# A change to a kernel

A Trainium2 kernel in raw Bass. Each change is traced through the code before it is run; then its result is given, and at the end why.

## The inputs

The reference program's inputs, by name, type and shape:

~~~text
x: float32 [8, 384, 32, 32]
L0_conv_qkvo_w: float32 [1536, 384, 1, 1]
L0_conv_qkvo_b: float32 [1536]
L0_conv_lepe_w: float32 [384, 1, 5, 5]
L0_conv_lepe_b: float32 [384]
L0_conv_proj_w: float32 [384, 384, 1, 1]
L0_conv_proj_b: float32 [384]
L1_conv_x_proj_weight: float32 [4, 44, 384]
L1_conv_dt_projs_weight: float32 [4, 384, 12]
L1_conv_dt_projs_bias: float32 [4, 384]
L1_conv_A_logs: float32 [1536, 16]
L1_conv_Ds: float32 [1536]
L1_conv_ln_weight: float32 [384]
L1_conv_ln_bias: float32 [384]
L2_conv_offset: float32 [48, 2]
L3_conv_wq: float32 [192, 384]
L3_conv_bq: float32 [192]
L3_conv_wk: float32 [192, 384]
L3_conv_bk: float32 [192]
L3_conv_wv: float32 [384, 384]
L3_conv_bv: float32 [384]
L3_conv_w_proj: float32 [384, 384]
L3_conv_b_proj: float32 [384]
L3_conv_bn_gamma: float32 [384]
L3_conv_bn_beta: float32 [384]
L3_conv_bn_mean: float32 [384]
L3_conv_bn_var: float32 [384]
L3_conv_w_se1: float32 [96, 384]
L3_conv_b_se1: float32 [96]
L3_conv_w_se2: float32 [384, 96]
L3_conv_b_se2: float32 [384]
~~~

## The kernel

This version passes the check below. Parts that the changes do not touch are left out, as marked.

~~~python
import numpy as np
import concourse.bass as bass
from concourse import mybir
from contextlib import ExitStack
F32 = mybir.dt.float32
ACT = mybir.ActivationFunctionType
ALU = mybir.AluOpType
AX = mybir.AxisListType
B, C, HH, WW = 8, 384, 32, 32
L = HH * WW
P = 128
NC = C // P
LB = L // P
# ... lines 14 to 27 stand in the diff
QC3 = QK3 // 2
SE = C // 4
# ... lines 30 to 36 left out
DIRS = [(1, 0), (1, 1), (0, 0), (0, 1)]
def schedule(attention, scans):
    before = {}
    def put(u, *ev):
        before.setdefault(u, []).append(ev)
    per = STEPS1 // K
    for run in range(STEPS1 // GN_):
        u = GN_ * run + GN_ + LAG
        put(u, "y", run)
        if run >= 2 * per // GN_ - NC and run < 2 * per // GN_:
            put(u, "m", run - (2 * per // GN_ - NC))
    for k in range(1, K):
        for hf in range(2):
            put(per * k - 22 + 3 * hf, "x", k, hf)
        for c in range(NC):
            u = per * k - 6 + GN_ * c
            put(u, "d", k, 2 * c)
# ... lines 54 to 75 stand in the diff
def slot_used(i):
    k, n = i // N, i % N
    return STEPS1 // K * k + NC * GN_ * (n // GN_) + (NC - 1) * GN_ + n % GN_ + 1
# ... lines 79 to 81 left out
    def at(self, img, n):
        return img * self.per + (n + 1)
def build(nc, t):
    ctx = ExitStack()
    with ctx:
        def sb(name, cols, parts=P):
            return ctx.enter_context(nc.sbuf_tensor(name, [parts, cols], F32))
        signals = []
        def sem(name, per):
            s = Signal(ctx.enter_context(nc.semaphore(name)), per)
            if per:
                signals.append(s)
            return s
        ident = sb("ident", P)
# ... lines 96 to 101 left out
        w_dt = sb("w_dt", C)
        derived = sb("derived", 32)
        half_neg = sb("half_neg", 8)
        gn_t = sb("gn_t", 96)
# ... lines 106 to 108 left out
        X = sb("X", NC * L)
        R_ = sb("R", 47 * 1024)
        gn0_t = sb("gn0_t", 40)
        ps = ctx.enter_context(nc.psum_tensor("ps", [P, 8, HALF], F32))
        ga = group_avg[:, :].rearrange("p (a b m) -> p a b m", a=NC, b=NC)
        X3 = X[:, :].rearrange("p (c l) -> p c l", c=NC)
        def reg(at, words):
            return R_[:, at:at + words]
        def vec(name, c):
            i = VEC[name] * NC + c
            return vecs[:, i:i + 1]
        def banks(b):
            return ps[:, b:b + 2, :].rearrange("p b n -> p (b n)")
        K1 = 1024
        def chunks(at):
            return reg(at, NC * L).rearrange("p (c l) -> p c l", c=NC)
        def blocks(at):
# ... lines 126 to 134 stand in the diff
        wo0 = weights(12 * K1, C)
        wp0 = weights(12 * K1 + NC * C, C)
        gate0 = [reg((40 + i) * K1, K1) for i in range(2)]
        res = chunks(42 * K1)
        vpad = reg(45 * K1, 36 * 36)
        U, ysum, dt, dtu = chunks(16 * K1), blocks(19 * K1), chunks(22 * K1), chunks(25 * K1)
# ... lines 141 to 146 stand in the diff
        xn2 = chunks(16 * K1)
        rows2 = reg(19 * K1, 3 * K1).rearrange("p (j s) -> p j s", s=32)
        mid2 = reg(22 * K1, 3 * K1).rearrange("p (g m) -> p g m", m=P)
        out2 = reg(25 * K1, 3 * K1).rearrange("p (j s) -> p j s", s=32)
# ... lines 151 to 161 left out
        wg3 = weights(6 * K1, C)
        at3 = 28 * K1 + (POS + PG) * P
        wq3, wk3 = weights(at3, QK3), weights(at3 + NC * QK3, QK3)
        wv3, wp3 = weights(at3 + 2 * NC * QK3, C), weights(at3 + NC * (2 * QK3 + C), C)
# ... lines 166 to 172 stand in the diff
        cst3 = derived[:, 9:12]
        qb3 = derived[:, 12:14]
        tmp_d = derived[:, 14:20]
        c_in = sem("consts_loaded", 0)
# ... lines 177 to 203 left out
        qk_ps = sem("qk_projected", 6)
# ... lines 205 to 223 stand in the diff
        xd_ps = sem("xproj_in_psum", 2 * K)
        xd_sb = sem("xproj_evacuated", 2 * K)
        bc_st = sem("bc_rows_stored", 32 * K)
        bc_ld = [sem(f"bc_rows_loaded{i}", 16 * len(range(i, K * N, SLOTS))) for i in range(SLOTS)]
        dt_ps = sem("dt_in_psum", 2 * K * NC)
        dt_abs = sem("dt_abs_read", 2 * K * NC)
# ... lines 230 to 236 left out
        a_sb = sem("decay_ready", STEPS1)
        b_sb = sem("drive_ready", STEPS1)
        h_sb = sem("state_ready", STEPS1)
# ... lines 240 to 289 left out
        def _(sp):
            for s in signals:
                sp.sem_inc(s.h, 1)
# ... lines 293 to 299 stand in the diff
                    src = t["offset"][q * PG:(q + 1) * PG, :].rearrange("g d -> (g d)")
                    sp.dma_start(R_[32 * q:32 * q + 32, 64:64 + 2 * PG],
                                 src[None, :].to_broadcast([32, 2 * PG])).then_inc(c_in.h, 16)
                src = t["offset"].rearrange("g d -> (g d)")
                sp.dma_start(R_[:, 96:96 + 2 * POS], src[None, :].to_broadcast([P, 2 * POS])).then_inc(c_in.h, 16)
# ... lines 305 to 310 left out
            def scans(img):
                for k in range(K):
                    at = 64 * (k % 2)
                    sp.wait_ge(dt_ps.h, dt_ps.at(img, 2 * NC * max(k - 1, 0)))
                    sp.dma_start(w_dt[at + 32:at + 32 + R, :], t["w_dt"][:, k * C:(k + 1) * C]).then_inc(wd_in.h, 16)
# ... lines 316 to 350 left out
                sp.dma_start(xn0, img3(t["x"], img)).then_inc(xb_in.h, 16)
# ... lines 352 to 358 stand in the diff
                sp.wait_ge(y3_ps.h, y3_ps.at(img, 0))
                before_attention(img + 1)
                scans(img)
# ... lines 362 to 372 left out
        def _(pe):
            def group_mean(src, col):
                for m in range(NC):
                    near = [a for a in range(NC) if abs(a - m) < 2]
                    for a in near:
                        mm = pe.matmul(ps[:, 7, col + m:col + m + 1], ga[:, a, m, :], src[:, a:a + 1],
# ... lines 379 to 397 left out
            def turn_blocks(bank, src):
                for b in range(LB):
                    mm = pe.matmul(ps[:, bank + b // 4, (b % 4) * P:(b % 4 + 1) * P], src(b), ident[:, :],
                                   start=True, stop=True, is_transpose=True)
                return mm
            def before_attention(img, norm=None):
# ... lines 404 to 409 left out
                for i in range(6):
                    if i >= 2:
                        pe.wait_ge(qk_sb.h, qk_sb.at(img, i - 1))
                    project(banks(2 * (i % 2)), w0a[:, :, i * P:(i + 1) * P], rows_of(xa0)).then_inc(qk_ps.h, 1)
# ... lines 414 to 417 left out
                for b in range(LB):
                    if b >= 2:
                        pe.wait_ge(vt_sb.h, vt_sb.at(img, b - 1))
                    for c in range(NC):
# ... lines 422 to 473 stand in the diff
                turn_blocks(4, lambda b: vT[:, b, m * P:(m + 1) * P]).then_inc(lv_ps.h, 1)
# ... lines 475 to 495 stand in the diff
                    u = k
                if kind == "m":
                    c = u
                    pe.wait_ge(y_sb.h, y_sb.at(img, STEPS1 // 2 // GN_ - NC + c + 1))
                    turn_blocks(4, lambda b: ysum[:, b, c * P:(c + 1) * P]).then_inc(mg_ps.h, 1)
                    pe.wait_ge(mg_sb.h, mg_sb.at(img, c + 1))
                    turn_blocks(4, lambda b: turned[:, b * P:(b + 1) * P]).then_inc(mg_tp.h, 1)
                if kind == "x":
                    if k == 0 and u == 0:
                        pe.wait_ge(gn_out.h, gn_out.at(img, 1))
                    if u:
# ... lines 507 to 516 stand in the diff
                    at = 64 * (k % 2) + 32
                    if u == 0:
                        pe.wait_ge(xd_sb.h, xd_sb.at(img, 2 * k + 2))
# ... lines 520 to 526 stand in the diff
                    pe.wait_ge(hc_sb.h, hc_sb.at(img, i + 1))
                    if i % GN_ == 0:
                        if i == 0:
                            pe.wait_ge(gn_out.h, gn_out.at(img, 1))
                        elif 0 <= i // GN_ - (STEPS1 // 2 // GN_ - NC + 1) < NC:
                            pe.wait_ge(mg_y.h, mg_y.at(img, i // GN_ - (STEPS1 // 2 // GN_ - NC)))
                        else:
                            pe.wait_ge(y_sb.h, y_sb.at(img, i // GN_))
                        if i >= NC * GN_:
                            c = i // GN_ % NC
# ... lines 537 to 554 stand in the diff
                    if c == 2:
                        pe.wait_ge(g_sb.h, g_sb.at(img, 1))
                    for b in range(LB):
                        mm = pe.matmul(ps[:, 2 * (c % 2) + b // 4, (b % 4) * P:(b % 4 + 1) * P],
                                       ysum[:, b, c * P:(c + 1) * P], ident[:, :], start=True, stop=True,
                                       is_transpose=True)
                    mm.then_inc(lt_ps.h, 1)
# ... lines 562 to 566 left out
                for r in range(6):
                    if r >= 2:
                        pe.wait_ge(m2_sb.h, m2_sb.at(img, r - 1))
                    for j in range(4):
                        gh = 4 * r + j
                        mm = pe.matmul(ps[:, r % 2, j * P:(j + 1) * P], rows2[:, 4 * gh:4 * gh + 4, :], shift_y[:, gh // 2, :],
# ... lines 573 to 645 left out
                for c in range(NC):
                    mm = pe.matmul(ps[0:SE, 0, 0:1], wse1[:, c, :], se_t[:, 8 + c:9 + c], start=c == 0, stop=c == NC - 1)
                mm.then_inc(se_h.h, 1)
                pe.wait_ge(se_hr.h, se_hr.at(img, 1))
                for c in range(NC):
                    mm = pe.matmul(ps[:, 1, c:c + 1], wse2[:, c * P:(c + 1) * P], se_t[0:SE, 12:13], start=True, stop=True)
                mm.then_inc(se_z.h, 1)
                pe.wait_ge(se_w.h, se_w.at(img, 1))
                pe.wait_ge(y3_sb.h, y3_sb.at(img, 2 * NC))
                for m in range(NC):
# ... lines 656 to 681 stand in the diff
            for ev in schedule(False, True):
                scan(B - 1, *ev)
# ... lines 684 to 690 stand in the diff
                at = 1024 + which * 8192
                for lo, wide in [(at, n * 32)] + [(at + 2048 + 64 * j, n) for j in range(5)]:
                    act.activation(R_[:, lo:lo + wide], R_[:, lo:lo + wide], ACT.Exp, scale=-2.0).then_inc(pre_a.h, 1)
            act.wait_ge(pre_v.h, 3)
            def before_attention(img):
                for i in range(6):
                    act.wait_ge(qk_ps.h, qk_ps.at(img, i + 1))
                    if i < 3:
                        act.activation(q4[:, i, :], banks(2 * (i % 2)), ACT.Identity, bias=qb[:, i:i + 1], scale=SC0)\
                            .then_inc(qk_sb.h, 1)
# ... lines 701 to 722 stand in the diff
                    act.wait_ge(lp_sb.h, lp_sb.at(img, m))
                inner = vpad.rearrange("p (h w) -> p h w", w=36)[:, 2:34, 2:34]
                act.activation(inner, banks(4).rearrange("p (h w) -> p h w", w=WW), ACT.Identity, bias=vec("bv", m))\
                    .then_inc(lv_sb.h, 1)
            def after_attention(img):
                for m in range(NC):
                    act.wait_ge(vo_ps.h, vo_ps.at(img, m + 1))
                    if m == 2:
                        act.wait_ge(r_sb.h, r_sb.at(img, 1))
                    act.activation(gate0[m % 2], banks(2 * (m % 2)), ACT.Identity, bias=vec("bo", m)).then_inc(vo_sb.h, 1)
            def scan(img, kind, k, u=0):
                if kind in "xdlt":
                    cols, back = DIRS[k]
                if kind in "sym":
                    u = k
                if kind == "x":
                    act.wait_ge(xd_ps.h, xd_ps.at(img, 2 * k + u + 1))
# ... lines 740 to 753 stand in the diff
                    act.drain()
                    act.activation(dtu[:, u, :], dtu[:, u, :], ACT.Ln, bias=1.0).then_inc(dt_ln.h, 1)
                if kind == "y":
                    act.wait_ge(y_ps.h, y_ps.at(img, GN_ * (u + 1)))
                    act.activation(ysum[:, :, (u % NC) * P:(u % NC + 1) * P], banks(4).rearrange("p (b c) -> p b c", b=LB),
                                   ACT.Copy).then_inc(y_sb.h, 1)
                if kind == "s" and u < STEPS1:
                    i, k, c, n = place(u)
                    cols, back = DIRS[k]
                    if n == 0:
                        act.wait_ge(dt_sum.h, dt_sum.at(img, k * NC + c + 1))
                    if i >= 2:
                        act.wait_ge(h_sb.h, h_sb.at(img, i - 1))
                    elif i == 0:
                        act.wait_ge(gn_out.h, gn_out.at(img, 1))
                    col = (cols + 2 * back) * NC * N + c * N + n
                    act.activation(decay[i % 2], dt[:, c, :], ACT.Exp, scale=negA[:, col:col + 1]).then_inc(a_sb.h, 1)
            def layers_1_to_3(img, ahead=True):
# ... lines 772 to 794 left out
                def exps3(u):
# ... lines 796 to 798 left out
                    act.activation(prob3[u % 2], banks(2 * (u % 2)), ACT.Exp, bias=se_t[:, 16 + u:17 + u],
                                   accum_out=se_t[:, 24 + u:25 + u]).then_inc(s3_ex.h, 1)
                def turned3(u):
                    act.wait_ge(s3_tp.h, s3_tp.at(img, u + 1))
                    hf, j = u // 4, u % 4
                    act.activation(prT3[hf][:, :, j * P:(j + 1) * P], banks(4).rearrange("p (b q) -> p b q", b=LB),
                                   ACT.Copy).then_inc(s3_ts.h, 1)
                def values3(hf):
                    for m in range(NC):
                        i = hf * NC + m
                        act.wait_ge(y3_ps.h, y3_ps.at(img, i + 1))
                        act.activation(y3[:, m, hf * HALF:(hf + 1) * HALF], ps[:, 6 + i % 2, :], ACT.Identity,
                                       bias=vec("bv3", m), accum_out=se_t[:, i:i + 1]).then_inc(y3_sb.h, 1)
# ... lines 812 to 819 left out
                act.wait_ge(se_zb.h, se_zb.at(img, 1))
# ... lines 821 to 835 stand in the diff
                after_attention(img + 1)
            for ev in schedule(False, True):
                scan(B - 1, *ev)
            layers_1_to_3(B - 1, ahead=False)
        @block.gpsimd
        def _(pool):
# ... lines 842 to 848 left out
            def group_norm(img, g):
                pool.wait_ge(gn_eps.h, gn_eps.at(img, g + 1))
                pool.tensor_tensor(gn_t[:, 32:35], gn_t[:, 24:27], half_neg[:, 0:3], ALU.pow).then_inc(gn_rstd.h, 1)
            def scan(img, kind, k, u=0):
                if kind in "xdlt":
                    cols, back = DIRS[k]
                if kind in "sym":
                    u = k
                if kind == "t":
                    c = u
                    pool.wait_ge(dt_sum.h, dt_sum.at(img, k * NC + c + 1))
                    u_in, d_in, d_out = U[:, c, :], dt[:, c, :], dtu[:, c, :]
                    if cols:
# ... lines 862 to 869 stand in the diff
            def layers_1_to_3(img, ahead=True):
# ... lines 871 to 882 left out
            for ev in schedule(False, True):
                scan(B - 1, *ev)
# ... lines 885 to 891 stand in the diff
            for which, (n, off) in enumerate(((PG, R_[:, 64:64 + 2 * PG].rearrange("p (g d) -> p g d", d=2)[:, :, 1]),
                                              (POS, R_[:, 96:96 + 2 * POS].rearrange("p (g d) -> p g d", d=2)[:, :, 0]))):
                at = 1024 + which * 8192
                expo = R_[:, at:at + n * 32].rearrange("p (g y) -> p g y", y=32)
# ... lines 896 to 988 left out
            def group_norm(img, g, dst):
# ... lines 990 to 993 left out
                v.tensor_scalar(gn_t[:, 24:27], ps[:, 7, 8:11], EPS, None, ALU.add).then_inc(gn_eps.h, 1)
                v.wait_ge(gn_rstd.h, gn_rstd.at(img, g + 1))
                normalize(dst, X3, gn_t).then_inc(gn_out.h, 1)
            def before_attention(img, norm=None):
# ... lines 998 to 1002 left out
                v.tensor_scalar(gn0_t[:, 24:27], ps[:, 7, 8:11], EPS, None, ALU.add).then_inc(g0_eps.h, 1)
# ... lines 1004 to 1006 left out
                    group_norm(norm, 0, U)
# ... lines 1008 to 1026 stand in the diff
                v.wait_ge(lv_sb.h, lv_sb.at(img, m + 1))
                for j in range(25):
# ... lines 1029 to 1032 left out
                    else:
                        v.drain()
                        ins = v.scalar_tensor_tensor(sum3, win, w, sum3, ALU.mult, ALU.add)
                ins.then_inc(lp_sb.h, 1)
            def after_attention(img):
# ... lines 1038 to 1045 stand in the diff
                v.wait_ge(xr_in.h, xr_in.at(img, 16))
                for m in range(NC):
                    v.wait_ge(p0_ps.h, p0_ps.at(img, m + 1))
                    v.scalar_tensor_tensor(X3[:, m, :], banks(2 * (m % 2)), vec("proj_b", m), X3[:, m, :],
                                           ALU.add, ALU.add).then_inc(x1.h, 1)
                v.drain()
            def scan(img, kind, k, u=0):
                if kind in "xdlt":
                    cols, back = DIRS[k]
                if kind in "sym":
                    u = k
                if kind == "m":
                    c = u
                    v.wait_ge(mg_ps.h, mg_ps.at(img, c + 1))
                    v.scalar_tensor_tensor(turned.rearrange("p (h w) -> p h w", w=WW),
                                           U[:, c, :].rearrange("p (h w) -> p h w", w=WW), dsum[:, c:c + 1],
                                           banks(4).rearrange("p (w h) -> p h w", h=HH), ALU.mult, ALU.add)\
                        .then_inc(mg_sb.h, 1)
                    v.wait_ge(mg_tp.h, mg_tp.at(img, c + 1))
                    v.tensor_copy(ysum[:, :, c * P:(c + 1) * P], banks(4).rearrange("p (b c) -> p b c", b=LB))\
                        .then_inc(mg_y.h, 1)
                    v.drain()
                if kind == "t":
                    v.wait_ge(dt_ln.h, dt_ln.at(img, k * NC + u + 1))
                    v.tensor_tensor(dt[:, u, :], dt[:, u, :], dtu[:, u, :], ALU.add).then_inc(dt_sum.h, 1)
                if kind == "s":
                    if u < STEPS1:
                        i, k, c, n = place(u)
                        slot = (k * N + n) % SLOTS
                        if c == 0:
                            v.wait_ge(bc_ld[slot].h, bc_ld[slot].at(img, 16 * ((k * N + n) // SLOTS + 1)))
                        if n == 0:
# ... lines 1078 to 1093 stand in the diff
                    v.memset(vpad, 0.0)
                bst = stats[:, 0:48].rearrange("p (b s) -> p b s", s=6)
# ... lines 1096 to 1102 left out
                v.tensor_scalar(ln_t[:, 24:32], agg[:, :, 1], EPS, None, ALU.add).then_inc(ln_st.h, 1)
# ... lines 1104 to 1151 left out
                v.tensor_scalar(se_t[:, 8:11], se_t[:, 8:11], 1.0 / L, None, ALU.mult).then_inc(se_pool.h, 1)
# ... lines 1153 to 1156 left out
                v.tensor_tensor(se_t[:, 33:36], ps[:, 1, 0:3], vec3("bse2"), ALU.add).then_inc(se_zb.h, 1)
# ... lines 1158 to 1162 left out
                for c in range(NC):
                    ins = v.tensor_scalar(wg3[:, c, :], wp3[:, c, :], se_t[:, 54 + c:55 + c], None, ALU.mult)
                ins.then_inc(se_w.h, 1)
                for m in range(NC):
# ... lines 1167 to 1184 stand in the diff
                after_attention(img + 1)
            group_norm(B - 1, 0, U)
            for ev in schedule(False, True):
# ... lines 1188 to 1191 left out
def kernel(**inputs):
# ... lines 1193 to 1195 left out
    ds, dtb = a["L1_conv_Ds"].reshape(K, C), a["L1_conv_dt_projs_bias"]
    qb_ = a["L0_conv_qkvo_b"]
    cols = [qb_[0:C], qb_[C:2 * C], qb_[2 * C:3 * C], qb_[3 * C:], a["L0_conv_lepe_b"], a["L0_conv_proj_b"],
# ... lines 1199 to 1210 left out
    arrays = {
# ... lines 1212 to 1217 left out
        "w_xproj": _chunks(xw.transpose(2, 0, 1).reshape(C, K * XR)),
        "w_dt": a["L1_conv_dt_projs_weight"][[cols + 2 * back for cols, back in DIRS]].transpose(2, 0, 1).reshape(R, K * C),
        "w_proj0": w3(a["L0_conv_proj_w"].reshape(C, C)),
# ... lines 1221 to 1226 stand in the diff
    }
# ... lines 1228 to 1239 left out
~~~

## The check

Each version is built for the chip and then run in the instruction-level simulator with its race detector on. The run must end, and the outputs must be finite and agree with the reference within bounds. A version can fail by a data race, a semaphore race, a deadlock, NaN or inf, wrong values, a read of memory that it has not written, or a refusal by the build. The simulator fills memory that was never written with NaN and refuses most reads of bytes that still belong to an earlier tile.

## Change 1, to the kernel above

~~~diff
--- before.py
+++ after.py
@@ -14,14 +14,17 @@
 HALF = 512
 HEADS, HD = 12, 32
 SC0 = HD ** -0.5
-STEPS0 = HEADS * LB
+GH = 4
+GROUPS0 = HEADS // GH
+SB = 2 * LB
+TB = 2 * LB * (GH // 2)
 K, R, N = 4, 12, 16
 XR = R + 2 * N
 GN_ = 4
 SLOTS = 5
 STEPS1 = K * NC * N
 HELD = 5
-LAG = 3
+LAG = 2
 POS, CPP = 48, 8
 PG = POS // 4
 QK3 = 192
@@ -54,22 +57,42 @@
             put(u + 1, "d", k, 2 * c + 1)
             put(u + 2, "l", k, c)
             put(u + 4, "t", k, c)
-    for a in range(STEPS0 + 1):
-        put(2 * a + 1, "a", a)
-        put(2 * a + 2, "o", a)
-        put(2 * a + 2, "p", a)
-        put(2 * a + 2, "e", a)
+    whole = STEPS1 // GROUPS0
+    first = whole // 4
+    for g in range(GROUPS0):
+        u0 = whole * g
+        for n in range(SB):
+            put(u0 + n * first // SB, "S", SB * g + n)
+            put(u0 + n * first // SB, "R", SB * g + n)
+        put(u0 + first, "N", g)
+        for j in range(TB):
+            u = u0 + first + j * (whole - first) // TB
+            put(u, "T", TB * g + j)
+            put(u, "E", TB * g + j)
+            if j:
+                put(u, "V", TB * g + j - 1)
+                if j == TB // 2:
+                    put(u, "O", 2 * g)
+        put(u0 + whole, "V", TB * g + TB - 1)
+        put(u0 + whole, "O", 2 * g + 1)
     order = [("x", 0, hf) for hf in range(2)]
     for c in range(NC):
         order += [("d", 0, 2 * c), ("d", 0, 2 * c + 1)]
     for c in range(NC):
         order += [("l", 0, c), ("t", 0, c)]
     for u in range(STEPS1 + LAG + 1):
-        order += before.get(u, [])
+        evs = before.get(u, [])
+        order += [ev for ev in evs if ev[0] in "VO"] + [ev for ev in evs if ev[0] not in "VO"]
         if u < STEPS1 + LAG:
             order.append(("s", u))
-    order += [(kind, STEPS0 + i) for i in (1, 2) for kind in "oape"]
-    return [ev for ev in order if (attention if ev[0] in "oape" else scans)]
+    return [ev for ev in order if (attention if ev[0] in "SRNTEVO" else scans)]
+def bursts_so_far(order):
+    seen, out = dict.fromkeys("STxd", 0), []
+    for ev in order:
+        out.append(dict(seen))
+        if ev[0] in seen:
+            seen[ev[0]] += 1
+    return out
 def place(i):
     k, u = i // (STEPS1 // K), i % (STEPS1 // K)
     return i, k, u // GN_ % NC, GN_ * (u // (NC * GN_)) + u % GN_
@@ -126,9 +149,14 @@
             return reg(at, NC * L).rearrange("p (b c) -> p b c", b=LB)
         def weights(at, cols):
             return reg(at, NC * cols).rearrange("p (c o) -> p c o", c=NC)
-        q4, k4, vT, heads = chunks(0), chunks(3 * K1), blocks(6 * K1), blocks(9 * K1)
-        probs = [reg((12 + i) * K1, K1) for i in range(2)]
-        probsT = [reg((14 + i) * K1, K1).rearrange("p (b q) -> p b q", b=LB) for i in range(2)]
+        q4, k4, vT, heads = chunks(0), chunks(3 * K1), blocks(6 * K1), chunks(9 * K1)
+        pT = [reg((12 + i) * K1, K1).rearrange("p (j q) -> p j q", j=2) for i in range(2)]
+        maxrow = reg(14 * K1, K1).rearrange("p (b q) -> p b q", b=LB)
+        rinv = sb("rinv", HALF)
+        negm = sb("negm", P)
+        ones = sb("ones", P)
+        mx = sb("mx", 2 * GH * LB)
+        own = sb("own_block", LB)
         xn0 = chunks(16 * K1)
         xa0 = chunks(19 * K1)
         w0a = weights(28 * K1, 3 * C)
@@ -141,6 +169,7 @@
         bc = [reg((28 + 2 * i) * K1, 2 * K1).rearrange("p (t l) -> p t l", t=2) for i in range(SLOTS)]
         turned = reg(38 * K1, K1)
         decay = [reg((40 + i) * K1, K1) for i in range(2)]
+        drive = banks(6)
         state = [reg(at * K1, K1) for at in (39, 42, 43, 44, 45)]
         xdbl = reg(46 * K1, K1)
         gel = decay
@@ -166,7 +195,7 @@
         wse1 = weights(at3 + NC * (2 * QK3 + 2 * C), SE)
         at3 += NC * (2 * QK3 + 2 * C + SE)
         wse2 = R_[0:SE, at3:at3 + C]
-        negmax, rowsum, rowinv = (gn_t[:, i:i + 8] for i in (64, 72, 80))
+        mx4 = mx[:, :].rearrange("p (r b f) -> p r b f", r=GH, b=LB)
         qb = derived[:, 0:3]
         dsum = derived[:, 3:6]
         inv3 = derived[:, 6:9]
@@ -205,19 +234,20 @@
         qk_sb = sem("qk_evacuated", 6)
         vt_ps = sem("vT_projected", LB)
         vt_sb = sem("vT_evacuated", LB)
-        s_ps = sem("scores_ready", STEPS0)
-        s_max = sem("rowmax_ready", STEPS0)
-        s_exp = sem("probs_ready", STEPS0)
-        t_ps = sem("probsT_in_psum", STEPS0)
-        t_sb = sem("probsT_ready", STEPS0)
-        pv_ps = sem("head_out_in_psum", STEPS0)
-        o_sb = sem("head_out_ready", STEPS0)
+        s_ps = sem("scores_for_max", GROUPS0 * SB)
+        s_max = sem("rowmax_ready", GROUPS0 * SB)
+        n_sb = sem("negmax_ready", GROUPS0)
+        n_ps = sem("negmax_turned", GROUPS0)
+        n_row = sem("maxrow_ready", GROUPS0)
+        t_ps = sem("scoresT_ready", GROUPS0 * TB)
+        t_exp = sem("probsT_ready", GROUPS0 * TB)
+        pv_ps = sem("products_done", GROUPS0 * TB)
+        o_sb = sem("heads_ready", 2 * GROUPS0)
         lv_ps = sem("v_transposed", NC)
         lv_sb = sem("v_padded", NC)
         lp_sb = sem("depthwise_term_ready", NC)
         vo_ps = sem("gate_projected", NC)
         vo_sb = sem("gate_evacuated", NC)
-        hT_ps = sem("heads_transposed", NC)
         r_sb = sem("gated_result_ready", NC)
         p0_ps = sem("proj0_in_psum", NC)
         x1 = sem("x1_ready", NC)
@@ -293,7 +323,7 @@
             for name, dst in [("ident", ident[:, :]), ("group_avg", group_avg[:, :]), ("vecs", vecs[:, :]),
                               ("vec96", vec96[0:QC3, :]), ("lepe_w", lepe_w[:, :]), ("A_logs", negA[:, :]),
                               ("w_xproj", w_xproj[:, :]),
-                              ("row_index", R_[:, 0:1]), ("col_row", R_[:, 32:64])]:
+                              ("row_index", R_[:, 0:1]), ("col_row", R_[:, 32:64]), ("own_block", own[:, :])]:
                 sp.dma_start(dst, t[name]).then_inc(c_in.h, 16)
             with nc.allow_non_contiguous_dma(reason="48 offsets, once"):
                 for q in range(4):
@@ -352,7 +382,7 @@
             def load_residual(img):
                 sp.dma_start(X3, img3(t["x"], img)).then_inc(xr_in.h, 16)
             before_attention(0)
-            sp.wait_ge(pv_ps.h, pv_ps.at(0, STEPS0))
+            sp.wait_ge(pv_ps.h, pv_ps.at(0, GROUPS0 * TB))
             load_gate(0)
             load_residual(0)
             with sp.Fori(0, B - 1) as img:
@@ -422,52 +452,72 @@
                         mm = pe.matmul(ps[:, 4 + b % 2, 0:C], xa0[:, c, b * P:(b + 1) * P], w0a[:, c, 2 * C:3 * C],
                                        start=c == 0, stop=c == NC - 1)
                     mm.then_inc(vt_ps.h, 1)
-            def attention(img, kind, a, alone=False):
-                if kind not in "ap":
-                    return
-                if kind == "a" and a == 0:
-                    pe.wait_ge(qk_sb.h, qk_sb.at(img, 6))
-                    pe.wait_ge(vt_sb.h, vt_sb.at(img, LB))
-                if kind == "a" and a < STEPS0:
-                    h, qc = a // LB, a % LB
-                    row = 32 * (h % 4)
-                    bank = 4 * (a % 2) if alone else 0
-                    if alone and a >= 2:
-                        pe.wait_ge(s_exp.h, s_exp.at(img, a - 1))
-                    if a and not alone:
-                        pe.wait_ge(s_exp.h, s_exp.at(img, a))
-                    for hf in range(2):
-                        mm = pe.matmul(ps[:, bank + hf, :], q4[row:row + HD, h // 4, qc * P:(qc + 1) * P],
-                                       k4[row:row + HD, h // 4, hf * HALF:(hf + 1) * HALF], start=True, stop=True)
+            def attention(img, kind, a, so_far, scans=0):
+                if kind == "S":
+                    g, qc, hf = a // SB, a % SB // 2, a % 2
+                    if a == 0:
+                        pe.wait_ge(qk_sb.h, qk_sb.at(img, 6))
+                        pe.wait_ge(vt_sb.h, vt_sb.at(img, LB))
+                    bank = 0 if scans else 4 * (a % 2)
+                    if scans and a:
+                        pe.wait_ge(s_max.h, s_max.at(img, a))
+                    if not scans and a >= 2:
+                        pe.wait_ge(s_max.h, s_max.at(img, a - 1))
+                    if a % SB == 0 and g:
+                        pe.wait_ge(t_exp.h, t_exp.at(img, TB * g))
+                        pe.wait_ge(o_sb.h, o_sb.at(img, 2 * g))
+                    if scans and so_far["x"]:
+                        pe.wait_ge(xd_sb.h, xd_sb.at(img - 1, so_far["x"]))
+                    if scans and so_far["d"]:
+                        pe.wait_ge(dt_abs.h, dt_abs.at(img - 1, so_far["d"]))
+                    for r in range(GH):
+                        mm = pe.matmul(ps[:, bank + r, :], q4[HD * r:HD * r + HD, g, qc * P:(qc + 1) * P],
+                                       k4[HD * r:HD * r + HD, g, hf * HALF:(hf + 1) * HALF], start=True, stop=True)
                     mm.then_inc(s_ps.h, 1)
-                if kind == "a" and 1 <= a <= STEPS0:
-                    u = a - 1
-                    pe.wait_ge(s_exp.h, s_exp.at(img, u + 1))
-                    if u >= 1:
-                        pe.wait_ge(t_sb.h, t_sb.at(img, u))
-                    if alone and a >= 2:
-                        products_ready(img, a)
-                    for b in range(LB):
-                        mm = pe.matmul(ps[:, 2 + b // 4, (b % 4) * P:(b % 4 + 1) * P], probs[u % 2][:, b * P:(b + 1) * P],
-                                       ident[:, :], start=True, stop=True, is_transpose=True)
-                        if alone and a >= 2:
-                            pv = product(a, b)
+                if kind == "N":
+                    pe.wait_ge(n_sb.h, n_sb.at(img, a + 1))
+                    if scans and so_far["x"]:
+                        pe.wait_ge(xd_sb.h, xd_sb.at(img - 1, so_far["x"]))
+                    if scans and so_far["d"]:
+                        pe.wait_ge(dt_abs.h, dt_abs.at(img - 1, so_far["d"]))
+                    pe.matmul(ps[:, 0, 0:P], negm[:, :], ident[:, :], start=True, stop=True, is_transpose=True)\
+                        .then_inc(n_ps.h, 1)
+                if kind == "T":
+                    g, qh, kb, pair = a // TB, a % TB // (2 * LB), a % (2 * LB) // 2, a % 2
+                    bank = 0 if scans else 4 * (a % 2)
+                    if a % TB == 0:
+                        pe.wait_ge(n_row.h, n_row.at(img, g + 1))
+                    if scans and a:
+                        pe.wait_ge(t_exp.h, t_exp.at(img, a))
+                    if not scans and a >= 2:
+                        pe.wait_ge(t_exp.h, t_exp.at(img, a - 1))
+                    if scans and so_far["x"]:
+                        pe.wait_ge(xd_sb.h, xd_sb.at(img - 1, so_far["x"]))
+                    if scans and so_far["d"]:
+                        pe.wait_ge(dt_abs.h, dt_abs.at(img - 1, so_far["d"]))
+                    for j in range(2):
+                        row = HD * (2 * pair + j)
+                        pe.matmul(ps[:, bank + j, :], k4[row:row + HD, g, kb * P:(kb + 1) * P],
+                                  q4[row:row + HD, g, qh * HALF:(qh + 1) * HALF], start=True, stop=False)
+                    for j in range(2):
+                        row = HD * (2 * pair + j)
+                        mm = pe.matmul(ps[:, bank + j, :], ones[row:row + LB, :],
+                                       maxrow[row:row + LB, 4 * qh:4 * qh + 4, :], start=False, stop=True)
                     mm.then_inc(t_ps.h, 1)
-                    if alone and a >= 2:
-                        pv.then_inc(pv_ps.h, 1)
-                if kind == "p" and a == STEPS0 + 1:
-                    products_ready(img, a)
-                    for b in range(LB):
-                        pv = product(a, b)
-                    pv.then_inc(pv_ps.h, 1)
-            def products_ready(img, a):
-                pe.wait_ge(t_sb.h, t_sb.at(img, a - 1))
-                if a > 2:
-                    pe.wait_ge(o_sb.h, o_sb.at(img, a - 2))
-            def product(a, b):
-                h = (a - 2) // LB
-                return pe.matmul(ps[:, 6, 0:HD], probsT[a % 2][:, b, :], vT[:, b, HD * h:HD * h + HD],
-                                 start=b == 0, stop=b == LB - 1)
+                if kind == "V":
+                    g, qh, kb, pair = a // TB, a % TB // (2 * LB), a % (2 * LB) // 2, a % 2
+                    if kb == 0 and pair == 0 and a:
+                        pe.wait_ge(o_sb.h, o_sb.at(img, 2 * g + qh))
+                    pe.wait_ge(t_exp.h, t_exp.at(img, a + 1))
+                    for j in range(2):
+                        row = HD * (2 * pair + j)
+                        pe.matmul(ps[row:row + HD, 2, :], vT[:, kb, P * g + row:P * g + row + HD], pT[a % 2][:, j, :],
+                                  start=kb == 0, stop=kb == LB - 1)
+                    for j in range(2):
+                        row = HD * (2 * pair + j)
+                        mm = pe.matmul(ps[row:row + HD, 3, :], ones[:, 0:HD], pT[a % 2][:, j, :],
+                                       start=kb == 0, stop=kb == LB - 1)
+                    mm.then_inc(pv_ps.h, 1)
             def turn_v(img, m):
                 if m:
                     pe.wait_ge(lv_sb.h, lv_sb.at(img, m))
@@ -475,21 +525,25 @@
             def after_attention(img):
                 pe.wait_ge(g0_again.h, g0_again.at(img, 1))
                 pe.wait_ge(wb_in.h, wb_in.at(img, 32))
-                pe.wait_ge(o_sb.h, o_sb.at(img, STEPS0))
+                pe.wait_ge(o_sb.h, o_sb.at(img, 2 * GROUPS0))
                 for m in range(NC):
                     if m == 2:
                         pe.wait_ge(vo_sb.h, vo_sb.at(img, 1))
                     project(banks(2 * (m % 2)), wo0[:, :, m * P:(m + 1) * P], rows_of(xn0)).then_inc(vo_ps.h, 1)
-                    if m == 2:
-                        pe.wait_ge(r_sb.h, r_sb.at(img, 1))
-                    turn_blocks(4 + 2 * (m % 2), lambda b: heads[:, b, m * P:(m + 1) * P]).then_inc(hT_ps.h, 1)
                 pe.wait_ge(r_sb.h, r_sb.at(img, NC))
                 for m in range(NC):
                     if m == 2:
                         pe.wait_ge(x1.h, x1.at(img, 1))
                     project(banks(2 * (m % 2)), wp0[:, :, m * P:(m + 1) * P], rows_of(res)).then_inc(p0_ps.h, 1)
             wx = w_xproj[:, :].rearrange("p (c k r) -> p c k r", c=NC, k=K)
-            def scan(img, kind, k, u=0, beside=0):
+            def bank0_free(img, so_far, attention):
+                if attention:
+                    pe.wait_ge(qk_sb.h, qk_sb.at(img, 6))
+                if attention and so_far["S"]:
+                    pe.wait_ge(s_max.h, s_max.at(img, so_far["S"]))
+                if attention and so_far["T"]:
+                    pe.wait_ge(t_exp.h, t_exp.at(img, so_far["T"]))
+            def scan(img, kind, k, u=0, so_far=None, attention=0):
                 if kind in "xdlt":
                     cols, back = DIRS[k]
                 if kind in "sym":
@@ -507,10 +561,11 @@
                         pe.wait_ge(xd_sb.h, xd_sb.at(img, 2 * k + 1))
                     elif k:
                         pe.wait_ge(dt_abs.h, dt_abs.at(img, 2 * NC * k))
+                    bank0_free(img + 1, so_far, attention)
                     for c in range(NC):
                         rhs = U[:, c, :]
                         rhs = transposed(rhs)[:, u * 16:u * 16 + 16, :] if cols else rhs[:, u * HALF:(u + 1) * HALF]
-                        mm = pe.matmul(ps[0:XR, 7, :], wx[:, c, cols + 2 * back, :], rhs, start=c == 0, stop=c == NC - 1)
+                        mm = pe.matmul(ps[0:XR, 0, :], wx[:, c, cols + 2 * back, :], rhs, start=c == 0, stop=c == NC - 1)
                     mm.then_inc(xd_ps.h, 1)
                 if kind == "d":
                     c, hf = u // 2, u % 2
@@ -520,7 +575,8 @@
                         pe.wait_ge(wd_in.h, wd_in.at(img, 16 * (k + 1)))
                     else:
                         pe.wait_ge(dt_abs.h, dt_abs.at(img, 2 * NC * k + u))
-                    pe.matmul(ps[:, 7, :], w_dt[at:at + R, c * P:(c + 1) * P], xdbl[at:at + R, hf * HALF:(hf + 1) * HALF],
+                    bank0_free(img + 1, so_far, attention)
+                    pe.matmul(ps[:, 0, :], w_dt[at:at + R, c * P:(c + 1) * P], xdbl[at:at + R, hf * HALF:(hf + 1) * HALF],
                               start=True, stop=True).then_inc(dt_ps.h, 1)
                 if kind == "s" and u >= LAG:
                     i = u - LAG
@@ -537,18 +593,12 @@
                             for b in range(0, LB, 4):
                                 pe.matmul(ps[:, 4 + b // 4, :], ident[:, :], ysum[:, b:b + 4, c * P:(c + 1) * P],
                                           start=True, stop=False, skip_group_check=True)
-                    if beside >= 2:
-                        products_ready(img + 1, beside)
                     for b in range(LB):
                         mm = pe.matmul(ps[:, 4 + b // 4, (b % 4) * P:(b % 4 + 1) * P],
                                        state[i % HELD][:, b * P:(b + 1) * P], ident[:, :],
                                        start=i < NC * GN_ and i % GN_ == 0 and b % 4 == 0, stop=i % GN_ == GN_ - 1,
                                        is_transpose=True, skip_group_check=True)
-                        if beside >= 2:
-                            pv = product(beside, b)
                     mm.then_inc(y_ps.h, 1)
-                    if beside >= 2:
-                        pv.then_inc(pv_ps.h, 1)
             def layers_1_to_3(img, ahead=True):
                 pe.wait_ge(ln_o.h, ln_o.at(img, 1))
                 for c in range(NC):
@@ -656,26 +706,22 @@
                     if m == 2:
                         pe.wait_ge(f_sb.h, f_sb.at(img, 1))
                     project(banks(2 * (m % 2)), wg3[:, :, m * P:(m + 1) * P], rows_of(y3)).then_inc(f_ps.h, 1)
-            pe.wait_ge(c_in.h, 16 * 14)
+            pe.wait_ge(c_in.h, 16 * 15)
             before_attention(0)
-            for ev in schedule(True, False):
-                attention(0, *ev, alone=True)
+            order = schedule(True, False)
+            for ev, so_far in zip(order, bursts_so_far(order)):
+                attention(0, *ev, so_far)
             for m in range(NC):
                 turn_v(0, m)
             after_attention(0)
             with pe.Fori(0, B - 1) as img:
                 before_attention(img + 1, norm=img)
-                beside = 0
-                for ev in schedule(True, True):
-                    if ev[0] == "p" and ev[1] <= STEPS0:
-                        beside = ev[1]
-                    elif ev[0] in "oape":
-                        attention(img + 1, *ev)
-                    elif ev[0] == "s":
-                        scan(img, *ev, beside=beside)
-                        beside = 0
+                order = schedule(True, True)
+                for ev, so_far in zip(order, bursts_so_far(order)):
+                    if ev[0] in "SRNTEVO":
+                        attention(img + 1, *ev, so_far, scans=1)
                     else:
-                        scan(img, *ev)
+                        scan(img, *ev, so_far=so_far, attention=1)
                 layers_1_to_3(img)
                 after_attention(img + 1)
             group_norm(B - 1, 0)
@@ -684,7 +730,7 @@
             layers_1_to_3(B - 1, ahead=False)
         @block.scalar
         def _(act):
-            act.wait_ge(c_in.h, 16 * 14)
+            act.wait_ge(c_in.h, 16 * 15)
             act.activation(negA[:, :], negA[:, :], ACT.Exp).then_inc(pre_a.h, 1)
             act.wait_ge(pre_v.h, 1)
             for which, n in enumerate((PG, POS)):
@@ -701,22 +747,13 @@
                     else:
                         act.activation(k4[:, i - 3, :], banks(2 * (i % 2)), ACT.Identity, bias=vec("bk", i - 3))\
                             .then_inc(qk_sb.h, 1)
-            def attention(img, kind, a, alone=False):
-                if kind != "e":
-                    return
-                if a < STEPS0:
-                    act.wait_ge(s_max.h, s_max.at(img, a + 1))
+            def attention(img, kind, a, scans=0):
+                if kind == "E":
+                    bank = 0 if scans else 4 * (a % 2)
+                    act.wait_ge(t_ps.h, t_ps.at(img, a + 1))
                     if a >= 2:
-                        act.wait_ge(t_ps.h, t_ps.at(img, a - 1))
-                    act.activation(probs[a % 2], banks(4 * (a % 2) if alone else 0), ACT.Exp, bias=negmax[:, a % 8:a % 8 + 1],
-                                   accum_out=rowsum[:, a % 8:a % 8 + 1]).then_inc(s_exp.h, 1)
-                if 1 <= a <= STEPS0:
-                    u = a - 1
-                    act.wait_ge(t_ps.h, t_ps.at(img, u + 1))
-                    if u >= 2:
-                        act.wait_ge(pv_ps.h, pv_ps.at(img, u - 1))
-                    act.activation(probsT[u % 2].rearrange("p b q -> p (b q)"), banks(2), ACT.Copy)\
-                        .then_inc(t_sb.h, 1)
+                        act.wait_ge(pv_ps.h, pv_ps.at(img, a - 1))
+                    act.activation(pT[a % 2].rearrange("p j q -> p (j q)"), banks(bank), ACT.Exp).then_inc(t_exp.h, 1)
             def pad_v(img, m):
                 act.wait_ge(lv_ps.h, lv_ps.at(img, m + 1))
                 if m:
@@ -740,14 +777,14 @@
                     at = 64 * (k % 2)
                     if k >= 2 and u == 0:
                         act.wait_ge(bc_st.h, bc_st.at(img, 32 * (k - 1)))
-                    act.activation(xdbl[at:at + XR, u * HALF:(u + 1) * HALF], ps[0:XR, 7, :], ACT.Copy).then_inc(xd_sb.h, 1)
+                    act.activation(xdbl[at:at + XR, u * HALF:(u + 1) * HALF], ps[0:XR, 0, :], ACT.Copy).then_inc(xd_sb.h, 1)
                 if kind == "d":
                     c, hf = u // 2, u % 2
                     part = dtu[:, c, hf * HALF:(hf + 1) * HALF]
                     act.wait_ge(dt_ps.h, dt_ps.at(img, 2 * NC * k + u + 1))
-                    act.activation(dt[:, c, hf * HALF:(hf + 1) * HALF], ps[:, 7, :], ACT.Relu,
+                    act.activation(dt[:, c, hf * HALF:(hf + 1) * HALF], ps[:, 0, :], ACT.Relu,
                                    bias=vec(f"dtb{cols + 2 * back}", c))
-                    act.activation(part, ps[:, 7, :], ACT.Abs, bias=vec(f"dtb{cols + 2 * back}", c)).then_inc(dt_abs.h, 1)
+                    act.activation(part, ps[:, 0, :], ACT.Abs, bias=vec(f"dtb{cols + 2 * back}", c)).then_inc(dt_abs.h, 1)
                     act.drain()
                     act.activation(part, part, ACT.Exp, scale=-1.0)
                 if kind == "l":
@@ -821,15 +858,15 @@
                 act.activation(se_t[:, 36:39], se_t[:, 33:36], ACT.Exp, scale=-1.0).then_inc(se_e.h, 1)
             before_attention(0)
             for ev in schedule(True, False):
-                attention(0, *ev, alone=True)
+                attention(0, *ev)
             for m in range(NC):
                 pad_v(0, m)
             after_attention(0)
             with act.Fori(0, B - 1) as img:
                 before_attention(img + 1)
                 for ev in schedule(True, True):
-                    if ev[0] in "oape":
-                        attention(img + 1, *ev)
+                    if ev[0] in "SRNTEVO":
+                        attention(img + 1, *ev, scans=1)
                     else:
                         scan(img, *ev)
                 layers_1_to_3(img)
@@ -862,8 +899,8 @@
                         u_in = transposed(u_in)
                         d_in, d_out = (a.rearrange("p (w h) -> p w h", h=HH) for a in (d_in, d_out))
                     pool.tensor_tensor(d_out, d_in, u_in, ALU.mult).then_inc(dt_sb.h, 1)
-                if kind == "s" and 1 <= u <= STEPS1:
-                    i, k, c, n = place(u - 1)
+                if kind == "s" and u < STEPS1:
+                    i, k, c, n = place(u)
                     pool.wait_ge(h_sb.h, h_sb.at(img, i + 1))
                     pool.tensor_tensor(state[i % HELD], state[i % HELD], bc[(k * N + n) % SLOTS][:, 1, :], ALU.mult)\
                         .then_inc(hc_sb.h, 1)
@@ -885,7 +922,7 @@
             layers_1_to_3(B - 1, ahead=False)
         @block.vector
         def _(v):
-            v.wait_ge(c_in.h, 16 * 14)
+            v.wait_ge(c_in.h, 16 * 15)
             v.memset(shifts, 0.0)
             sidx, yrow = R_[:, 0:1], R_[:, 32:64]
             kinds = []
@@ -1008,19 +1045,26 @@
                 for b in range(LB):
                     v.wait_ge(vt_ps.h, vt_ps.at(img, b + 1))
                     v.tensor_copy(vT[:, b, :], ps[:, 4 + b % 2, 0:C]).then_inc(vt_sb.h, 1)
-            def attention(img, kind, a, alone=False):
-                if kind == "o" and a >= 3:
-                    u = a - 3
-                    v.wait_ge(s_exp.h, s_exp.at(img, u + 1))
-                    v.reciprocal(rowinv[:, u % 8:u % 8 + 1], rowsum[:, u % 8:u % 8 + 1])
+            def attention(img, kind, a, scans=0):
+                if kind == "R":
+                    g, qc, hf = a // SB, a % SB // 2, a % 2
+                    bank = 0 if scans else 4 * (a % 2)
+                    v.wait_ge(s_ps.h, s_ps.at(img, a + 1))
+                    v.tensor_reduce(mx4[:, :, qc, hf], ps[:, bank:bank + GH, :], AX.X, ALU.max).then_inc(s_max.h, 1)
+                if kind == "N":
+                    v.wait_ge(s_max.h, s_max.at(img, SB * (a + 1)))
+                    v.tensor_reduce(negm[:, :].rearrange("p (r j) -> p r j", r=GH)[:, :, 0:LB], mx4, AX.X, ALU.max, negate=True)\
+                        .then_inc(n_sb.h, 1)
+                    v.wait_ge(n_ps.h, n_ps.at(img, a + 1))
+                    v.tensor_tensor(maxrow, ps[:, 0:1, 0:P].to_broadcast([P, LB, P]),
+                                    own[:, :, None].to_broadcast([P, LB, P]), ALU.mult).then_inc(n_row.h, 1)
+                if kind == "O":
+                    g, qh = a // 2, a % 2
+                    v.wait_ge(pv_ps.h, pv_ps.at(img, 2 * LB * (a + 1)))
+                    v.reciprocal(rinv[:, :], ps[:, 3, :])
                     v.drain()
-                    v.wait_ge(pv_ps.h, pv_ps.at(img, u + 1))
-                    v.tensor_scalar(heads[:, u % LB, HD * (u // LB):HD * (u // LB) + HD], ps[:, 6, 0:HD],
-                                    rowinv[:, u % 8:u % 8 + 1], None, ALU.mult).then_inc(o_sb.h, 1)
-                if kind == "e" and a < STEPS0:
-                    v.wait_ge(s_ps.h, s_ps.at(img, a + 1))
-                    v.tensor_reduce(negmax[:, a % 8:a % 8 + 1], banks(4 * (a % 2) if alone else 0), AX.X, ALU.max, negate=True)\
-                        .then_inc(s_max.h, 1)
+                    v.tensor_tensor(heads[:, g, qh * HALF:(qh + 1) * HALF], ps[:, 2, :], rinv[:, :], ALU.mult)\
+                        .then_inc(o_sb.h, 1)
             def depthwise(img, m):
                 vp = vpad.rearrange("p (h w) -> p h w", w=36)
                 sum3 = res[:, m, :].rearrange("p (h w) -> p h w", w=WW)
@@ -1038,8 +1082,7 @@
                 v.wait_ge(xb_in.h, xb_in.at(img, 16))
                 normalize(xn0, xn0, gn0_t).then_inc(g0_again.h, 1)
                 for m in range(NC):
-                    v.wait_ge(hT_ps.h, hT_ps.at(img, m + 1))
-                    v.scalar_tensor_tensor(res[:, m, :], banks(4 + 2 * (m % 2)), vec("bv", m), res[:, m, :], ALU.add, ALU.add)
+                    v.scalar_tensor_tensor(res[:, m, :], heads[:, m, :], vec("bv", m), res[:, m, :], ALU.add, ALU.add)
                     v.drain()
                     v.wait_ge(vo_sb.h, vo_sb.at(img, m + 1))
                     v.tensor_tensor(res[:, m, :], res[:, m, :], gate0[m % 2], ALU.mult).then_inc(r_sb.h, 1)
@@ -1078,16 +1121,15 @@
                             v.wait_ge(dt_sb.h, dt_sb.at(img, k * NC + c + 1))
                         if i >= HELD:
                             v.wait_ge(y_ps.h, y_ps.at(img, i - HELD + 1))
-                        v.tensor_tensor(state[i % HELD], dtu[:, c, :], bc[slot][:, 0, :], ALU.mult).then_inc(b_sb.h, 1)
-                    if 1 <= u <= STEPS1:
-                        i, k, c, n = place(u - 1)
-                        back = DIRS[k][1]
+                        if i:
+                            v.wait_ge(h_sb.h, h_sb.at(img, i))
+                        v.tensor_tensor(drive, dtu[:, c, :], bc[slot][:, 0, :], ALU.mult).then_inc(b_sb.h, 1)
                         v.wait_ge(a_sb.h, a_sb.at(img, i + 1))
                         v.wait_ge(b_sb.h, b_sb.at(img, i + 1))
-                        d, s = decay[i % 2], state[i % HELD]
-                        if back:
-                            d, s = d[:, ::-1], s[:, ::-1]
-                        v.tensor_tensor_scan(s, d, s, 0.0, ALU.mult, ALU.add).then_inc(h_sb.h, 1)
+                        a, b, h = decay[i % 2], drive, state[i % HELD]
+                        if DIRS[k][1]:
+                            a, b, h = a[:, ::-1], b[:, ::-1], h[:, ::-1]
+                        v.tensor_tensor_scan(h, a, b, 0.0, ALU.mult, ALU.add).then_inc(h_sb.h, 1)
             def layers_1_to_3(img, ahead=True):
                 v.wait_ge(y_sb.h, y_sb.at(img, STEPS1 // GN_))
                 if ahead:
@@ -1167,18 +1209,20 @@
                     v.wait_ge(f_ps.h, f_ps.at(img, m + 1))
                     v.scalar_tensor_tensor(X3[:, m, :], banks(2 * (m % 2)), inv3[:, m:m + 1], X3[:, m, :],
                                            ALU.mult, ALU.add).then_inc(f_sb.h, 1)
+            v.memset(negm[:, :], 0.0)
+            v.memset(ones[:, :], 1.0)
             before_attention(0)
             v.memset(vpad, 0.0)
             for ev in schedule(True, False):
-                attention(0, *ev, alone=True)
+                attention(0, *ev)
             for m in range(NC):
                 depthwise(0, m)
             after_attention(0)
             with v.Fori(0, B - 1) as img:
                 before_attention(img + 1, norm=img)
                 for ev in schedule(True, True):
-                    if ev[0] in "oape":
-                        attention(img + 1, *ev)
+                    if ev[0] in "SRNTEVO":
+                        attention(img + 1, *ev, scans=1)
                     else:
                         scan(img, *ev)
                 layers_1_to_3(img)
@@ -1221,6 +1265,7 @@
         "row_index": (np.arange(P) % 32).astype(np.float32).reshape(P, 1),
         "col_row": np.tile(np.arange(32, dtype=np.float32), (P, 1)),
         "offset": a["L2_conv_offset"],
+        "own_block": (np.arange(P)[:, None] % 32 == np.arange(LB)[None, :]).astype(np.float32),
         "w_qkvo": w3(a["L0_conv_qkvo_w"].reshape(4 * C, C)),
         "wq3": w3(a["L3_conv_wq"]), "wk3": w3(a["L3_conv_wk"]), "wv3": w3(a["L3_conv_wv"]),
         "wp3": w3(a["L3_conv_w_proj"]), "wse1": w3(a["L3_conv_w_se1"]), "wse2": a["L3_conv_w_se2"].T,
~~~

### Trace

1. Hunks in order.
- Constants: GH=4, GROUPS0=3, SB=16, TB=32, LAG=2.
- `schedule`: events S, R, N, T, E, V, O replace a, o, p, e; `bursts_so_far` counts S, T, x, d.
- SBUF and PSUM: `heads` becomes chunks; `pT` at 12K and 13K words, `maxrow` at 14K; new `rinv`, `negm`, `ones`, `mx`, `own`; in PSUM `drive = banks(6)`; `mx4` is [P,4,8,2].
- Semaphores: `n_sb`, `n_ps`, `n_row`, `t_exp` new; `hT_ps` removed.
- SP: loads `own_block`; `pv_ps` wait becomes 96; on PE, ACT and DVE the `c_in` waits become 16*15.
- PE: S writes banks 0..3 (or 4..7), N bank 0, T banks 0,1 (or 4,5), V banks 2,3; x and d move from bank 7 to bank 0 behind `bank0_free`.
- ACT: E; x and d read bank 0.
- Pool: multiply at step u instead of u-1.
- DVE: R, N, O; gate reads `heads`; `drive` feeds the scan; memsets of `negm` and `ones`.
- Host: `own_block`.

2. `c_in`. Ten listed loads, four offset quarters and one broadcast give 15 DMAs, matching `16 * 15`.

3. Schedule. STEPS1=192, whole=64, first=16. S/R n sits at u0+n, N at u0+16, T/E j at u0+16+floor(1.5j), last at u0+62. V(j-1) shares the step of T j but is moved first. At j=0 nothing is moved, so N precedes T0. At j=16 the order is V15, O(2g), T16; V16 comes with T17. V31 and O(2g+1) sit at u0+64, ahead of the next S; the last is u=192, inside range(195). Counts are 48 S, 96 T, 96 V, 6 O, equal to the declared periods.

4. S without scans. S a waits `s_max` a-1, so R(a-2) has left the same four banks. Four row tiles write four different banks; the Trainium skill, PSUM — Partial Sum Buffer, forbids only different row tiles in one bank at once. S16 waits `t_exp` 32 and `o_sb` 2, freeing banks 0,1,4,5 and 2,3. With scans, S a waits `s_max` a, and the `xd_sb` and `dt_abs` waits cover ACT's bank 0 reads; the Relu read precedes the Abs read that increments `dt_abs`. At img=0 the loop counts for image index `img - 1` = 0, which is the scanned image.

5. N. DVE waits `s_max` 16(a+1) before reading `mx4`. `negm` column 32r+qc holds minus the max; other columns hold the memset zero. Is bank 0 free for the transpose? `n_sb` follows all R reads. The transposed row 32r+qc times `own` gives `maxrow[32r+qc, b, q]` nonzero only for b=qc. T a%32==0 waits `n_row`, so the DVE read of bank 0 is finished. Can x or d fall between N and T0? Both sit at u0+16 and were put after the x/d events of that step, adjacent, so no. `maxrow` of group g+1 overwrites after S waited `t_exp` 32(g+1), implying all T matmuls finished. `negm` rewrite follows `n_ps` on DVE. The `ones` memset is ordered before PE use through `vt_sb` and `n_row`.

6. T. Bank+j receives k·q with K=32 at row 32(2·pair+j), then `ones[row:row+8]` against `maxrow[row:row+8, 4qh:4qh+4]`, N=512, adding minus max per query. Both writes to a bank start at the same row, so they are the same row group. `q4` already carries SC0, so Exp needs no scale. Consecutive T with scans use different rows on banks 0,1, but `t_exp` a orders them. Without scans, `t_exp` a-1 covers bank reuse; T1 on banks 4,5 follows R15 through `n_row`. Operand start partition 96 occurs for pair 1, j=1; the passing code used `row = 32 * (h % 4)` and the Trainium skill, TensorE: Matmul & The Clock Gate, lists 0/32/64/96 as tile positions.

7. V, E, O. V writes `ps[row:row+32, 2]` and bank 3; each head has its own quadrant, and the zero region is bank × quadrant, so the four open groups do not clear each other. Nothing else writes banks 2,3 between; x and d use bank 0, y uses 4,5. E a waits `pv_ps` a-1 before overwriting `pT[a%2]`. O a waits `pv_ps` 16(a+1); V16 waits `o_sb` 1, V32 waits 2. O's `v.drain()` separates `rinv` write and read; the previous O's read is long finished via `o_sb` and `pv_ps`. Each DVE op has one PSUM input. Deadlock test: O0 needs V15, which needs E15, which needs T15 and V13, all earlier in the common order. Row sums are at least about 1, so the reciprocal is finite.

8. x and d on bank 0. `bank0_free` waits `qk_sb` 6, `s_max` and `t_exp` up to date. The `vt` stage uses banks 4,5 only. For k=1, x at u=26,29 and d at 42..51 interleave with T, and each side waits for the other's reader. For k=3, x at 122,125, d at 138,139 among S of group 2 and 142..147 around N at 144; d at 142,143 precede N, whose `dt_abs` wait covers them, and d at 146 follows T65 with its `t_exp` wait, which implies `n_row`. In the last image, attention=0; bank 0 was read by DVE's `x1` ops, and the first x waits `gn_out`, which DVE raises later.

9. `drive` in PSUM banks 6,7. DVE writes fp32, 1024 words, waits `h_sb` i before rewriting and `b_sb` i+1 before the scan. Group norm uses bank 7 columns; DVE reads them before raising `gn_out`, and its scan steps come after in its own stream behind those waits. The first write has no explicit wait, but the n==0 wait on `dt_sb` chains through x to `gn_out`. After the scans, `layers_1_to_3` on DVE waits `y_sb` 48. `state[i % HELD]` is guarded by `y_ps` i-4: PE handles i at step i+2, so DVE at step 5 needs PE step 2, which is earlier. PE step u needs `hc_sb` u-1 from Pool step u-2. ACT's decay waits `h_sb` i-1. `bc` slot release waits on SP are left out; any count on `b_sb` or `hc_sb` keeps its meaning. The "m" put lies at run 21..23 with u shifting with LAG; y at u=4run+6 follows PE's step 4run+5.

10. Removed `hT_ps`. DVE now reads `heads[:, m, :]` directly, written by DVE's own O. For image 0, `depthwise` with drains lies between. `res` was written by depthwise, followed by `normalize`; the earlier wait on `hT_ps` implied nothing about `lp_sb` directly. The last depthwise write of `res[:, 2]` increments `lp_sb`; drains inside the m=0 and m=1 trips precede the m=2 read, and for m=0 the depthwise m=1 drains do. The removed PE wait on `r_sb` 1 guarded only banks 4,5.

11. Space. R is 188 KiB, X 12 KiB; additions are 2048+512+512+256+32 = 3360 bytes. Lines 96 to 101 and 106 to 108 are left out, so the total cannot be formed; `group_avg` (about 4.5 KiB) and `w_dt` (1.5 KiB) put it near 210 KiB, against 224 KiB active or about 208 KiB with scratch reserved per the Trainium skill, SBUF — State Buffer. That is unresolved.

12. Weighing. No fault follows from the printed lines. The riskiest new access is bank 0 shared by S, N, T, x and d, closed by `bank0_free` and the `so_far` waits. Residual risks are SBUF space and the handling of the mixed-K and interleaved accumulation groups. The forecast is a pass.

Verdict before the run: it passes the check (chance of passing: 57 in 100).

### Result

The version passed the check.

## Why change 1 passed

A near version failed with a data race:

~~~text
RaceCondition: Single-core race (core 0)
WRITE(ps) without proper synchronization with prior op READ(ps) which is DVE instruction #314, but this WRITE is only synchronized with DVE instructions through #313.
Prior Instruction I-14478 : DVE TensorScalarPtr wait:S[drive_ready]>=R[DVE_tmp_14474] out=[dt.float32@R_set+39936:[[48128, 128], [1, 1024]]] in=[dt.float32@R_set+40960:[[48128, 128], [1, 1024]], 0, dt.float32@ps_set+3072:[[4096, 128], [1, 1024]]] op0=AluOpType.mult reverse0=False op1=AluOpType.add reverse1=False apply_transpose=False is_tensor_scalar_addr=False is_scalar_tensor_tensor=True is_tensor_tensor_scan=True negate_second_output=False  update:S[state_ready]++1
[cut]
~~~

From that version to this one:

~~~diff
--- before.py
+++ after.py
@@ -1122,4 +1122,6 @@
                         if i >= HELD:
                             v.wait_ge(y_ps.h, y_ps.at(img, i - HELD + 1))
+                        if i:
+                            v.wait_ge(h_sb.h, h_sb.at(img, i))
                         v.tensor_tensor(drive, dtu[:, c, :], bc[slot][:, 0, :], ALU.mult).then_inc(b_sb.h, 1)
                         v.wait_ge(a_sb.h, a_sb.at(img, i + 1))
~~~

The new access most exposed to a race is `drive = banks(6)`, one buffer in PSUM banks 6 and 7 that DVE rewrites at every scan step. In the kernel before the change the product went into `state[i % HELD]`, one of five buffers, guarded by the `y_ps` wait. Now `v.tensor_tensor(drive, ...)` of step i comes after the `tensor_tensor_scan` of step i-1 in DVE's stream, and that scan reads `drive`.

The line that keeps this right is `v.wait_ge(h_sb.h, h_sb.at(img, i))` under `if i:`. The scan of step i-1 raises `h_sb` to count i on completion, so the write starts only after that read has ended.

The near version lacks these two lines. Its message names I-14478, a DVE scan that updates `state_ready` and reads `ps_set+3072` for 1024 elements: 6 × 512 = 3072, which is `drive`. The later write is not printed; it is likely the next step's product. The write is synchronized only through DVE #313, while the scan is #314. The `y_ps` wait reaches only the scan five steps back.

The rule comes from the message: the race detector does not take program order on DVE as ordering a write after an earlier read. The Trainium skill, VectorE: DVE Perf Modes, reports only the read-after-write form as measured unsafe; harm on a chip from this form is not run.

The trace in hindsight. Step 9 decided it: DVE "waits `h_sb` i before rewriting" names the line whose absence gave the near version's race. Steps 4, 5, 6 and 8 closed the sharing of bank 0.

Step 8 is right that "d at 142,143 precede N". For k=3 the d events sit at 138, 139, 142, 143 and 146, 147, S of group 2 spans 128 to 143, and N sits at 144. The step omits that 142 and 143 also fall among S; the `so_far` waits cover them. Step 12 named bank 0 as the riskiest new access, but the near version's race was on `drive`.

Steps 9 (`bc` release waits) and 11 rested partly on left-out lines. The pass settles SBUF space, operands at partition 96 and the interleaved accumulation groups for build and simulator only.

To carry over. When a change replaces rotating buffers with a single buffer that one engine both reads and rewrites in raw Bass, check that the rewrite comes behind a wait that covers the previous reader's completion, or an explicit drain, even when both instructions are on the same engine.
